# A change to a kernel

A Trainium2 kernel in Tile for eight cores. Each change is traced through the code before it is run; then its result is given, and at the end why.

## The inputs

From the reference program:

~~~python
kernel_name = 'mk_adaln_d1_jaxref_r4_572efa'
~~~

The reference program's inputs, by name, type and shape, before any split over the cores:

~~~text
L0_attn_x: bfloat16 [2, 2048, 256]
L0_attn_Wq: bfloat16 [256, 256]
L0_attn_bq: bfloat16 [256]
L0_attn_Wk: bfloat16 [256, 256]
L0_attn_bk: bfloat16 [256]
L0_attn_Wv: bfloat16 [256, 256]
L0_attn_bv: bfloat16 [256]
L0_attn_Wo: bfloat16 [256, 256]
L0_attn_bo: bfloat16 [256]
L0_ffn_w1: bfloat16 [8, 256, 128]
L0_ffn_b1: bfloat16 [8, 128]
L0_ffn_w2: bfloat16 [8, 128, 256]
L0_ffn_b2: bfloat16 [8, 256]
L0_ffn_centroids: bfloat16 [8, 256]
L0_ffn_w_route: bfloat16 [8, 256]
L0_c: bfloat16 [2, 256]
L0_wmod: bfloat16 [256, 1536]
~~~

## The kernel

This version passes the check below.

~~~python
from concourse import mybir, bass
from concourse.mybir import AxisListType, EngineType
from concourse.replica_groups import get_cc_xor_peer_info
F32 = mybir.dt.float32
BF = mybir.dt.bfloat16
A = mybir.AluOpType
ACT = mybir.ActivationFunctionType
def input_shard_spec():
    return {
        "L0_attn_x": ("core_a", ("core_b", "hbm"), None),
        "L0_c": ("core_a", None),
    }
def kernel(tc, ins, outs):
    nc = tc.nc
    V, S, P, T, SP = nc.vector, nc.scalar, nc.gpsimd, nc.tensor, nc.sync
    out = outs[0]
    groups = [list(range(8))]
    order = {EngineType.PE, EngineType.DVE, EngineType.Activation, EngineType.SP, EngineType.Pool}
    with (
        tc.sbuf_pool(name="k", bufs=1) as k,
        tc.sbuf_pool(name="w", bufs=2) as w,
        tc.psum_pool(name="ps", bufs=1) as ps,
    ):
        y = k.tile([128, 4, 256], BF, name="y")
        every = [k.tile([128, 8, 256], BF, name=f"every{t}") for t in range(4)]
        ov = out[:, :, :].rearrange("b (q p t) e -> p (b q) t e", q=4, p=128)
        with tc.manual_schedule(engines=order):
            x = k.tile([128, 4, 256], BF, name="x")
            xv = ins["L0_attn_x"][0, :, :].rearrange("(p t) e -> p t e", t=4)
            rowc = k.tile([2, 128], BF, name="rowc")
            rows = k.tile([12, 128], BF, name="rows")
            wm = k.tile([128, 2, 1536], BF, name="wm")
            wmv = ins["L0_wmod"][:, :].rearrange("(k p) n -> p k n", p=128)
            wk = k.tile([128, 2, 256], BF, name="wk")
            wv = k.tile([128, 2, 256], BF, name="wv")
            wq = k.tile([128, 2, 256], BF, name="wq")
            wo = k.tile([128, 2, 256], BF, name="wo")
            brow = k.tile([128, 512], BF, name="brow")
            w1 = k.tile([128, 8, 2, 128], BF, name="w1")
            w2 = k.tile([128, 8, 256], BF, name="w2")
            b2 = k.tile([128, 256], BF, name="b2")
            cen = k.tile([8, 256], BF, name="cen")
            wr = k.tile([8, 256], BF, name="wr")
            def wnat(n):
                return ins[n][:, :].rearrange("(c p) i -> p c i", p=128)
            def halves(n):
                return ins[n][:].rearrange("(k p) -> k p", p=128)
            dma = SP.dma_start
            dum = k.tile([128, 512], BF, name="dum")
            V.memset(dum[:], 0.0)
            ones = k.tile([128, 128], BF, name="ones")
            pid = nc.vector.partition_id()
            r0 = nc.vector.snap((pid // 4) * 4)
            V.memset(ones[:], 1.0)
            V.memset(brow[:], 0.0)
            V.memset(b2[:], 0.0)
            gpad = k.tile([128, 4, 128], BF, name="gpad")
            V.memset(gpad[:], 0.0)
            sel = k.tile([128, 128], BF, name="sel")
            V.memset(sel[:], 0.0)
            V.memset(sel[0:1, :], 1.0)
            dma(out=x[:, 0:2, :], in_=xv[:, 0:2, :])
            dma(out=rowc[:], in_=ins["L0_c"][:, :].rearrange("b (k p) -> (b k) p", p=128))
            dma(out=x[:, 2:4, :], in_=xv[:, 2:4, :])
            dma(out=wk[:], in_=wnat("L0_attn_Wk"))
            dma(out=wv[:], in_=wnat("L0_attn_Wv"))
            dma(out=wm[:, :, 0:512], in_=wmv[:, :, 0:512])
            dma(out=brow[0:1, 0:256], in_=ins["L0_attn_bk"][:].unsqueeze(0))
            dma(out=brow[32:33, 256:512], in_=ins["L0_attn_bv"][:].unsqueeze(0))
            dma(out=wq[:], in_=wnat("L0_attn_Wq"))
            dma(out=rows[0:2, :], in_=halves("L0_attn_bq"))
            dma(out=rows[2:4, :], in_=halves("L0_attn_bo"))
            dma(out=rows[4:12, :], in_=ins["L0_ffn_b1"][:, :])
            dma(out=wm[:, :, 512:1536], in_=wmv[:, :, 512:1536])
            dma(out=wo[:], in_=wnat("L0_attn_Wo"))
            dma(out=cen[:], in_=ins["L0_ffn_centroids"][:, :])
            dma(out=wr[:], in_=ins["L0_ffn_w_route"][:, :])
            dma(out=w2[:], in_=ins["L0_ffn_w2"][:, :, :].rearrange("e h d -> h e d"))
            for q in range(2):
                dma(out=b2[32 * q:32 * q + 4, :], in_=ins["L0_ffn_b2"][4 * q:4 * q + 4, :])
            dma(out=w1[:], in_=ins["L0_ffn_w1"][:, :, :].rearrange("e (p k) h -> p e k h", k=2))
            warm = k.tile([128, 1], F32, name="warm")
            S.activation(warm[:], ones[:, 0:1], ACT.Exp)
            ident = k.tile([128, 128], BF, name="ident")
            P.memset(ident[:], 0.0)
            P.affine_select(out=ident[:], in_=ident[:], compare_op=A.not_equal, fill=1.0, base=0,
                            pattern=[[-1, 128]], channel_multiplier=1)
            mhalf = k.tile([128, 4], F32, name="mhalf")
            P.memset(mhalf[:], -0.5)
            mask = k.tile([128, 8, 16], F32, name="mask")
            P.memset(mask[:], 1.0)
            P.affine_select(out=mask[:], in_=mask[:], compare_op=A.is_ge, fill=0.0, base=0,
                            pattern=[[-16, 8], [0, 16]], channel_multiplier=1)
            P.affine_select(out=mask[:], in_=mask[:], compare_op=A.is_ge, fill=0.0, base=15,
                            pattern=[[16, 8], [0, 16]], channel_multiplier=-1)
            selT = k.tile([64, 4, 128], BF, name="selT")
            P.memset(selT[:], 0.0)
            for base in (0, -32):
                P.affine_select(out=selT[:], in_=selT[:], compare_op=A.not_equal, fill=1.0, base=base,
                                pattern=[[-1, 4], [0, 128]], channel_multiplier=1)
            kvp = ps.tile([128, 512], F32, tag="m", bufs=2, name="kvp")
            idle = [kvp, True]
            def dummies(n, cols=256):
                for _ in range(n):
                    c = 512 if idle[1] else cols
                    T.matmul(idle[0][:, 0:c], dum[:, 0:128], dum[:, 0:c], start=idle[1], stop=False, skip_group_check=True)
                    idle[1] = False
            dummies(4, 512)
            def ln_stats(src, nt, nm, before_aggr=None, between=None, before_eps=None):
                st = w.tile([128, nt, 6], F32, name="st" + nm)
                mv = w.tile([128, nt, 2], F32, name="mv" + nm)
                for i in range(nt):
                    if i == 1 and between:
                        between()
                    V.bn_stats(st[:, i, :], src[:, i, :])
                if before_aggr:
                    before_aggr()
                for i in range(nt):
                    V.bn_aggr(mv[:, i, :], st[:, i, :])
                if before_eps:
                    before_eps()
                ve = w.tile([128, nt], F32, name="ve" + nm)
                V.tensor_scalar(ve[:], mv[:, :, 1], 1e-5, None, op0=A.add)
                rs = w.tile([128, nt], F32, name="rs" + nm)
                P.tensor_tensor(rs[:], ve[:], mhalf[:, 0:nt], op=A.pow)
                return mv, rs
            def norm(dst, src, mv, rs, i):
                V.tensor_scalar(dst[:, i, :], src[:, i, :], mv[:, i, 0:1], rs[:, i:i + 1], op0=A.subtract, op1=A.mult)
            hT = k.tile([128, 2, 512], BF, name="hT")
            aff1 = k.tile([128, 4], F32, name="aff1")
            ln, xns, kvs_, ems = {}, {}, {}, {}
            def norm1(t):
                xns[t] = k.tile([128, 1, 256], BF, name=f"xn{t}")
                mv, rs = ln[t // 2]
                V.tensor_scalar(xns[t][:, 0, :], x[:, t, :], mv[:, t % 2, 0:1], rs[:, t % 2:t % 2 + 1], op0=A.subtract, op1=A.mult)
            xps = {}
            def flip(t):
                xps[t] = ps.tile([128, 2, 128], BF, tag="tp", bufs=2, name="xp")
                for kk in range(2):
                    T.transpose(xps[t][:, kk, :], xns[t][:, 0, kk * 128:kk * 128 + 128], ident[:])
            def modulate(t):
                sl = slice(t * 128, t * 128 + 128)
                for kk in range(2):
                    if t % 2:
                        S.activation(hT[:, kk, sl], xps[t][:, kk, :], ACT.Identity, bias=aff1[:, kk:kk + 1], scale=aff1[:, 2 + kk:3 + kk])
                    else:
                        V.tensor_scalar(hT[:, kk, sl], xps[t][:, kk, :], aff1[:, 2 + kk:3 + kk], aff1[:, kk:kk + 1], op0=A.mult, op1=A.add)
            def mod_mm(chunks, nm, step=1):
                n = len(chunks) * 2
                mp = ps.tile([128, n, 2], F32, tag="m", bufs=2, name="mp" + nm)
                for j in range(n):
                    base = chunks[j // 2] * 256
                    cols = slice(base + (j % 2) * 128, base + (j % 2) * 128 + 128) if step == 1 else slice(base + j % 2, base + 256, 2)
                    for kk in range(2):
                        T.matmul(mp[:, j, :], wm[:, kk, cols], shl[:, kk, :], start=(kk == 0), stop=(kk == 1))
                return mp
            cTp = ps.tile([128, 2], BF, tag="m", bufs=2, name="cTp")
            T.transpose(cTp[:], rowc[:], ident[0:2, 0:2])
            cT = k.tile([128, 2], F32, name="cT")
            th = k.tile([128, 2], F32, name="th")
            ln[0] = ln_stats(x[:, 0:2, :], 2, "a0", lambda: V.tensor_copy(cT[:], cTp[:]))
            S.activation(th[:], cT[:], ACT.Tanh, scale=0.5)
            s2 = k.tile([128, 2], F32, name="s2")
            shl = k.tile([128, 2, 2], BF, name="shl")
            V.scalar_tensor_tensor(s2[:], th[:], 1.0, cT[:], op0=A.add, op1=A.mult)
            def mid_a():
                V.tensor_copy(shl[:, :, 0], s2[:])
            def mid_b():
                V.tensor_tensor(shl[:, :, 1], s2[:], shl[:, :, 0], op=A.subtract)
            ln[1] = ln_stats(x[:, 2:4, :], 2, "a1", mid_b, mid_a, lambda: norm1(0))
            norm1(1)
            wkvT = k.tile([128, 2, 512], BF, name="wkvT")
            dummies(4)
            for i, wt in enumerate((wk, wv)):
                tp = ps.tile([128, 2, 256], BF, tag="AB"[i], bufs=2, name="tpkv")
                for c in range(2):
                    for kk in range(2):
                        T.transpose(tp[:, kk, c * 128:c * 128 + 128], wt[:, c, kk * 128:kk * 128 + 128], ident[:])
                S.copy(wkvT[:, :, i * 256:i * 256 + 256], tp[:])
            dummies(1)
            mpa = mod_mm((0, 1), "a")
            flip(0)
            dummies(1)
            flip(1)
            m_a = k.tile([128, 4], F32, name="m_a")
            V.tensor_reduce(m_a[:], mpa[:], axis=AxisListType.X, op=A.add)
            V.tensor_scalar(aff1[:, 2:4], m_a[:, 2:4], 0.5, 1.0, op0=A.mult, op1=A.add)
            V.tensor_scalar(aff1[:, 0:2], m_a[:, 0:2], 0.5, None, op0=A.mult)
            modulate(0)
            norm1(2)
            norm1(3)
            allst = k.tile([128, 8, 66], BF, name="allst")
            exchange = tc.collective(replica_groups=groups, shared_outs=[allst[:]], sems=1)
            cc = exchange.__enter__()
            Vt = k.tile([128, 4, 256], BF, name="Vt")
            Rt = k.tile([128, 4, 256], BF, name="Rt")
            Et = k.tile([128, 4, 256], BF, name="Et")
            def state(t):
                for src in (Rt, Et):
                    for g in range(2):
                        gs = slice(g * 128, g * 128 + 128)
                        T.matmul(kvp[:, gs], Vt[:, t, gs], src[:, t, gs], start=False, stop=False, skip_group_check=True)
                    for g in range(2):
                        gs = slice(g * 128, g * 128 + 128)
                        T.matmul(kvp[:, 256 + g:257 + g], src[:, t, gs], ones[:, 0:1], start=False, stop=(t == 3 and src is Et), skip_group_check=True)
            def project_bias(b):
                kv = [ps.tile([128, 2, 256], F32, tag=tag, bufs=2, name="kv" + tag) for tag in "AB"]
                for t in (b, b + 2):
                    kvs_[t] = [kv[0][:, t // 2, :], kv[1][:, t // 2, :]]
                for i in range(2):
                    T.matmul(kv[i][:], ones[32 * i:32 * i + 32, :], brow[32 * i:32 * i + 32, i * 256:i * 256 + 256].unsqueeze(1).to_broadcast([32, 2, 256]), start=True, stop=False, skip_group_check=True)
            def project(t):
                for i in range(2):
                    for kk in range(2):
                        T.matmul(kvs_[t][i], hT[:, kk, t * 128:t * 128 + 128], wkvT[:, kk, i * 256:i * 256 + 256], start=False, stop=(kk == 1), skip_group_check=True)
            ems = {}
            def feat_min(t):
                ems[t] = w.tile([128, 256], BF, name="em")
                V.tensor_scalar(ems[t][:], kvs_[t][0], 0.0, None, op0=A.min)
            def feat_max(t):
                V.tensor_scalar(Rt[:, t, :], kvs_[t][0], 0.0, None, op0=A.max)
            def feat_act(t):
                S.copy(Vt[:, t, :], kvs_[t][1])
                S.activation(Et[:, t, :], ems[t][:], ACT.Exp)
            t1 = k.tile([128, 2, 512], BF, name="t1")
            QT = k.tile([128, 2, 512], BF, name="QT")
            mone = k.tile([128, 1], F32, name="mone")
            P.memset(mone[:], -1.0)
            wqT = k.tile([128, 2, 256], BF, name="wqT")
            rcol = k.tile([128, 12], F32, name="rcol")
            bq1 = k.tile([128, 2], F32, name="bq1")
            eqs, qps = {}, {}
            tpq_ = []
            def q_weights():
                tpq = ps.tile([128, 2, 256], BF, tag="m", bufs=2, name="tpq")
                tpq_.append(tpq)
                for c in range(2):
                    for kk in range(2):
                        T.transpose(tpq[:, kk, c * 128:c * 128 + 128], wq[:, c, kk * 128:kk * 128 + 128], ident[:])
            def q_bias():
                rowT = ps.tile([128, 12], BF, tag="m", bufs=2, name="rowT")
                T.transpose(rowT[:], rows[:], ident[0:12, 0:12])
                rowT_.append(rowT)
            rowT_ = []
            def q_bias2():
                S.copy(rcol[:], rowT_[0][:])
                P.tensor_scalar(bq1[:], rcol[:, 0:2], 1.0, None, op0=A.add)
            def q_mm(h):
                hs = slice(h * 256, h * 256 + 256)
                for c in range(2):
                    qps[h, c] = ps.tile([128, 256], F32, tag=("tp", "B")[h], bufs=2, name="qp")
                    for kk in range(2):
                        T.matmul(qps[h, c][:], wqT[:, kk, c * 128:c * 128 + 128], hT[:, kk, hs], start=(kk == 0), stop=(kk == 1))
            def q_evac(h, c):
                hs = slice(h * 256, h * 256 + 256)
                if c == 0:
                    S.activation(t1[:, 0, hs], qps[h, 0][:], ACT.Identity, bias=bq1[:, 0:1])
                else:
                    V.tensor_scalar(t1[:, 1, hs], qps[h, 1][:], bq1[:, 1:2], None, op0=A.add)
            def q_min(h):
                hs = slice(h * 256, h * 256 + 256)
                eqs[h] = w.tile([128, 2, 256], BF, name="eq")
                V.tensor_scalar(eqs[h][:], t1[:, :, hs], 1.0, None, op0=A.min)
            def q_exp(h):
                hs = slice(h * 256, h * 256 + 256)
                S.activation(eqs[h][:], eqs[h][:], ACT.Exp, bias=mone[:])
            def q_max(h):
                hs = slice(h * 256, h * 256 + 256)
                V.tensor_tensor(QT[:, :, hs], t1[:, :, hs], eqs[h][:], op=A.max)
            woT = k.tile([128, 2, 256], BF, name="woT")
            dga = k.tile([128, 2, 128], BF, name="dga")
            dgb = k.tile([128, 2, 128], BF, name="dgb")
            wos = k.tile([128, 2, 256], BF, name="wos")
            aff2 = k.tile([128, 4], F32, name="aff2")
            m_r = k.tile([128, 4, 2], F32, name="m_r")
            gab = k.tile([128, 2, 2], F32, name="gab")
            sgn = k.tile([128, 2, 2], F32, name="sgn")
            gboc = k.tile([128, 2], F32, name="gboc")
            def mod_gates():
                mp = ps.tile([128, 4, 2], F32, tag="m", bufs=2, name="mpg")
                for j in range(4):
                    base = (2, 5)[j // 2] * 256 + (j % 2) * 128
                    for kk in range(2):
                        T.matmul(mp[:, j, :], wm[:, kk, base:base + 128], shl[:, kk, :], start=(kk == 0), stop=(kk == 1))
                return mp
            def mod_gates2(mp):
                V.tensor_reduce(m_r[:, 0:2].rearrange("p a b -> p (a b)"), mp[:], axis=AxisListType.X, op=A.add)
                g = m_r[:, 0:2, :]
                P.tensor_scalar(sgn[:], g, 0.0, 0.5, op0=A.is_ge, op1=A.subtract)
                P.tensor_tensor(gab[:], sgn[:], g, op=A.mult)
                P.tensor_scalar(gab[:], gab[:], 2.0, 0.5, op0=A.mult, op1=A.max)
                P.tensor_tensor(gab[:], gab[:], sgn[:], op=A.mult)
                P.tensor_tensor(wos[:], wo[:], gab[:, 0, :].unsqueeze(2).to_broadcast([128, 2, 256]), op=A.mult)
            def mod_ffn():
                mp = ps.tile([128, 4, 2], F32, tag="m", bufs=2, name="mpf")
                for j in range(4):
                    base = (3, 4)[j // 2] * 256
                    for kk in range(2):
                        T.matmul(mp[:, j, :], wm[:, kk, base + j % 2:base + 256:2], shl[:, kk, :], start=(kk == 0), stop=(kk == 1))
                return mp
            def mod_ffn2(mp):
                V.tensor_reduce(m_r[:, 2:4].rearrange("p a b -> p (a b)"), mp[:], axis=AxisListType.X, op=A.add)
            def aff2_cols():
                P.tensor_scalar(aff2[:, 0:2], m_r[:, 2, :], 0.5, None, op0=A.mult)
                P.tensor_scalar(aff2[:, 2:4], m_r[:, 3, :], 0.5, 1.0, op0=A.mult, op1=A.add)
            def diag(dst, cols):
                P.tensor_tensor(dst[:], ident[:].unsqueeze(1).to_broadcast([128, 2, 128]), cols.unsqueeze(2).to_broadcast([128, 2, 128]), op=A.mult)
            tpo_ = []
            def wo_T_mm():
                tpo = ps.tile([128, 2, 256], BF, tag="B", bufs=2, name="tpo")
                tpo_.append(tpo)
                for c in range(2):
                    for kk in range(2):
                        T.transpose(tpo[:, kk, c * 128:c * 128 + 128], wos[:, c, kk * 128:kk * 128 + 128], ident[:])
            gb = k.tile([128, 256], F32, name="gb")
            def gb_rows():
                gbp = ps.tile([128, 256], F32, tag="B", bufs=2, name="gbp")
                for c in range(2):
                    T.matmul(gbp[:, c * 128:c * 128 + 128], ones[:], dgb[:, c, :], start=True, stop=True)
                S.copy(gb[:], gbp[:])
            w2g = k.tile([128, 8, 256], BF, name="w2g")
            b2g = k.tile([128, 256], BF, name="b2g")
            def w2_gate(lo, hi):
                for e in range(lo, hi):
                    P.tensor_tensor(w2g[:, e, :], w2[:, e, :], gb[:], op=A.mult)
            csq = k.tile([8, 256], F32, name="csq")
            css = k.tile([8, 1], F32, name="css")
            crn = k.tile([8, 1], F32, name="crn")
            cn = k.tile([8, 256], BF, name="cn")
            rT = k.tile([128, 2, 16], BF, name="rT")
            def router1():
                S.activation(csq[:], cen[:], ACT.Square, accum_out=css[:])
                P.tensor_scalar(css[:], css[:], 1e-24, None, op0=A.max)
                P.tensor_tensor(crn[:], css[:], mhalf[0:8, 0:1], op=A.pow)
            def router2():
                tpr = ps.tile([128, 2, 16], BF, tag="tp", bufs=2, name="tpr")
                for kk in range(2):
                    T.transpose(tpr[:, kk, 0:8], wr[:, kk:256:2], ident[0:8, 0:8])
                    T.transpose(tpr[:, kk, 8:16], cn[:, kk:256:2], ident[0:8, 0:8])
                S.copy(rT[:], tpr[:])
            project_bias(0)
            dummies(1)
            modulate(1)
            project(0)
            q_bias()
            feat_min(0)
            feat_max(0)
            feat_act(0)
            q_bias2()
            flip(2)
            project_bias(1)
            flip(3)
            project(1)
            modulate(2)
            modulate(3)
            feat_min(1)
            feat_max(1)
            feat_act(1)
            project(2)
            mpg = mod_gates()
            mod_gates2(mpg)
            state(0)
            project(3)
            feat_min(2)
            feat_max(2)
            feat_act(2)
            state(1)
            q_weights()
            P.tensor_tensor(gboc[:], rcol[:, 2:4], gab[:, 0, :], op=A.mult)
            feat_min(3)
            feat_max(3)
            feat_act(3)
            S.copy(wqT[:], tpq_[0][:])
            state(2)
            state(3)
            q_mm(0)
            q_mm(1)
            diag(dga, gboc[:])
            st = k.tile([128, 66], BF, name="kvst")
            for q in range(4):
                qs = slice(q * 32, q * 32 + 32)
                o = st[qs, 0:64].rearrange("p (g d) -> p g d", g=2)
                i_ = kvp[qs, 0:256].rearrange("p (g d) -> p g d", g=2)[:, :, q * 32:q * 32 + 32]
                V.tensor_copy(o, i_)
            V.tensor_copy(st[:, 64:66], kvp[:, 256:258])
            (recv,) = cc.sems
            inc = cc.remote_dma_broadcast_einops(allst[:], st[:], remote_sem=recv, repeat="R p f -> S p R f")
            cc.wait_inc(recv, inc, acquire=[allst[:]])
            exchange.__exit__(None, None, None)
            idle[:] = [ps.tile([128, 512], F32, tag="m", bufs=2, name="zeros"), True]
            q_evac(0, 0)
            q_evac(0, 1)
            mpf = mod_ffn()
            q_evac(1, 0)
            q_min(0)
            q_exp(0)
            q_evac(1, 1)
            wo_T_mm()
            S.copy(woT[:], tpo_[0][:])
            acc = []
            for h in range(2):
                ac = ps.tile([128, 2, 256], F32, tag="A", bufs=2, name=f"acc{h}")
                acc.append(ac)
                for i in range(2):
                    T.matmul(ac[:, i, :], ident[:], x[:, h + 2 * i, :], start=(i == 0), stop=False, skip_group_check=True)
                    for c in range(2):
                        T.matmul(ac[:, i, c * 128:c * 128 + 128], ones[:], dga[:, c, :], start=False, stop=False, skip_group_check=True)
            dummies(3)
            ksb = k.tile([128, 2, 8], BF, name="ksb")
            kss = k.tile([128, 2], F32, name="kss")
            V.tensor_reduce(kss[:], allst[:, bass.ds(r0, 4), 64:66].rearrange("p r f -> p f r"), axis=AxisListType.X, op=A.add)
            q_min(1)
            q_exp(1)
            V.tensor_tensor(ksb[:], kss[:].unsqueeze(2).to_broadcast([128, 2, 8]),
                            mask[:, :, 0].unsqueeze(1).to_broadcast([128, 2, 8]), op=A.mult)
            q_max(0)
            dps = []
            def den_mm(h):
                dp = ps.tile([128, 2, 16], F32, tag="m", bufs=2, name="dp")
                dps.append(dp)
                for i in range(2):
                    t = 2 * h + i
                    for g in range(2):
                        T.matmul(dp[:, i, g * 8:g * 8 + 8], QT[:, g, t * 128:t * 128 + 128], ksb[:, g, :], start=True, stop=True)
            den_mm(0)
            kvs = k.tile([128, 2, 32], F32, name="kvs")
            V.tensor_reduce(kvs[:].rearrange("p g d -> p (g d)"), allst[:, bass.ds(r0, 4), 0:64].rearrange("p r f -> p f r"), axis=AxisListType.X, op=A.add)
            kvb = k.tile([128, 2, 4, 32], BF, name="kvb")
            m32 = mask[:].rearrange("p (q a) d -> p q (a d)", a=2)
            P.tensor_tensor(kvb[:].rearrange("p g q d -> p g (q d)").rearrange("p g (q d) -> p g q d", q=4), kvs[:].unsqueeze(2).to_broadcast([128, 2, 4, 32]), m32.unsqueeze(1).to_broadcast([128, 2, 4, 32]), op=A.mult)
            mod_ffn2(mpf)
            diag(dgb, gab[:, 1, :])
            router1()
            aff2_cols()
            dummies(5)
            des, drs, Zs, zps = [], [], [], []
            def den1(h):
                de = w.tile([128, 2, 16], F32, name="de")
                V.tensor_scalar(de[:], dps[h][:], 1e-6, None, op0=A.add)
                des.append(de)
            def den2(h):
                dr = w.tile([128, 2, 16], F32, name="dr")
                V.reciprocal(dr[:], des[h][:])
                drs.append(dr)
            def den3(h):
                Z = w.tile([128, 2, 16, 16], BF, name="Z")
                Zs.append(Z)
                (V.tensor_copy if h == 0 else S.copy)(Z[:, 0], drs[h][:, 0].unsqueeze(2).to_broadcast([128, 16, 16]))
                S.copy(Z[:, 1], drs[h][:, 1].unsqueeze(2).to_broadcast([128, 16, 16]))
            def zmm(h):
                zp = ps.tile([128, 2, 256], F32, tag="B", bufs=2, name="zp")
                zps.append(zp)
                for i in range(2):
                    for g in range(2):
                        T.matmul(zp[:, g, i * 128:i * 128 + 128], Zs[h][:, i, g * 8:g * 8 + 8].rearrange("p h d -> p (h d)"), ident[:], start=True, stop=True)
            M = k.tile([128, 2, 256], BF, name="M")
            mp = ps.tile([128, 2, 256], F32, tag="tp", bufs=2, name="mprod")
            den1(0)
            den2(0)
            den3(0)
            for g in range(2):
                T.matmul(mp[:, g, :], kvb[:, g].rearrange("p q d -> p (q d)"), woT[:, g, :], start=True, stop=True)
            S.copy(M[:], mp[:])
            S.activation(warm[:], QT[:, 1, 0:1], ACT.Gelu)
            q_max(1)
            zmm(0)
            den_mm(1)
            gb_rows()
            def attend1(t):
                i = t % 2
                qz = w.tile([128, 2, 128], BF, name="qz", bufs=4)
                V.tensor_tensor(qz[:], zps[t // 2][:, :, i * 128:i * 128 + 128], QT[:, :, t * 128:t * 128 + 128], op=A.mult)
                return qz
            def attend2(t, qz):
                for g in range(2):
                    T.matmul(acc[t % 2][:, t // 2, :], qz[:, g, :], M[:, g, :], start=False, stop=False, skip_group_check=True)
            sts, mvs, ves, rss, nms, xn2 = {}, {}, {}, {}, {}, {}
            def ln_a(t):
                sts[t] = w.tile([128, 6], F32, name="st2", bufs=4)
                V.bn_stats(sts[t][:], acc[t % 2][:, t // 2, :])
            def ln_b(t):
                mvs[t] = w.tile([128, 2], F32, name="mv2", bufs=4)[:] if t < 2 else mv23[:, t - 2, :]
                V.bn_aggr(mvs[t], sts[t][:])
            def ln_c(t):
                ves[t] = w.tile([128, 1], F32, name="ve2", bufs=4)
                V.tensor_scalar(ves[t][:], mvs[t][:, 1:2], 1e-5, None, op0=A.add)
                rss[t] = w.tile([128, 1], F32, name="rs2", bufs=4)
                P.tensor_tensor(rss[t][:], ves[t][:], mhalf[:, 0:1], op=A.pow)
            nm3 = k.tile([128, 1], F32, name="nm3")
            mv23 = k.tile([128, 2, 2], F32, name="mv23")
            def ln_c23():
                ve = w.tile([128, 2], F32, name="ve23", bufs=1)
                rs = w.tile([128, 2], F32, name="rs23", bufs=1)
                V.tensor_scalar(ve[:], mv23[:, :, 1], 1e-5, None, op0=A.add)
                P.tensor_tensor(rs[:], ve[:], mhalf[:, 0:2], op=A.pow)
                for t in (2, 3):
                    rss[t] = rs[:, t - 2:t - 1]
            def ln_d(t):
                xn2[t] = w.tile([128, 256], BF, name="xn2", bufs=4)
                if t < 2:
                    nms[t] = w.tile([128, 1], F32, name="nm2", bufs=2)
                    V.scalar_tensor_tensor(nms[t][:], mvs[t][:, 0:1], -1.0, rss[t][:], op0=A.mult, op1=A.mult)
                    S.activation(xn2[t][:], acc[t][:, 0, :], ACT.Identity, bias=nms[t][:], scale=rss[t][:])
                elif t == 3:
                    V.scalar_tensor_tensor(nm3[:], mvs[t][:, 0:1], -1.0, rss[t], op0=A.mult, op1=A.mult)
                    S.activation(xn2[t][:], acc[1][:, 1, :], ACT.Identity, bias=nm3[:], scale=rss[t])
                else:
                    V.tensor_scalar(xn2[t][:], acc[0][:, 1, :], mvs[t][:, 0:1], rss[t], op0=A.subtract, op1=A.mult)
            dummies(3)
            qz0 = attend1(0)
            qz1 = attend1(1)
            attend2(0, qz0)
            attend2(1, qz1)
            V.tensor_scalar(cn[:], cen[:], crn[:], None, op0=A.mult)
            router2()
            ln_a(0)
            den1(1)
            ln_b(0)
            den2(1)
            ln_c(0)
            ln_a(1)
            den3(1)
            ln_b(1)
            ln_c(1)
            dummies(2)
            zmm(1)
            w2_gate(0, 4)
            h2T = k.tile([128, 2, 512], BF, name="h2T")
            xp2 = {}
            def flip2(t):
                h = t // 2
                if h not in xp2:
                    xp2[h] = [ps.tile([128, 256], BF, tag="tp", bufs=2, name="xp2") for _ in range(2)]
                for kk in range(2):
                    T.transpose(xp2[h][kk][:, (t % 2) * 128:(t % 2) * 128 + 128], xn2[t][:, kk:256:2], ident[:])
            def modulate2(h, kk):
                sl = slice(h * 256, h * 256 + 256)
                if kk:
                    S.activation(h2T[:, 1, sl], xp2[h][1][:], ACT.Identity, bias=aff2[:, 1:2], scale=aff2[:, 3:4])
                else:
                    V.tensor_scalar(h2T[:, 0, sl], xp2[h][0][:], aff2[:, 2:3], aff2[:, 0:1], op0=A.mult, op1=A.add)
            ges = [k.tile([128, 8, 256], BF, name=f"ge{h}") for h in range(2)]
            TAG = ["tp", "tp", "m", "tp", "m", "m", "m", "m"] + ["tp", "tp", "B", "m", "tp", "m", "tp", "m"]
            def up(h, e):
                sl = slice(h * 256, h * 256 + 256)
                hp = ps.tile([128, 256], F32, tag=TAG[8 * h + e], bufs=2, name="hp")
                for kk in range(2):
                    T.matmul(hp[:], w1[:, e, kk, :], h2T[:, kk, sl], start=(kk == 0), stop=(kk == 1))
                S.activation(ges[h][:, e, :], hp[:], ACT.Gelu, bias=rcol[:, 4 + e:5 + e])
            def route_sq(h):
                sl = slice(h * 256, h * 256 + 256)
                sq = w.tile([128, 2, 256], BF, name="sq")
                V.tensor_tensor(sq[:], h2T[:, :, sl], h2T[:, :, sl], op=A.mult)
                return sq
            def route_mm(h, sq):
                lp = ps.tile([128, 2, 17], F32, tag="m", bufs=2, name="lp")
                for i in range(2):
                    t = 2 * h + i
                    for kk in range(2):
                        T.matmul(lp[:, i, 0:16], h2T[:, kk, t * 128:t * 128 + 128], rT[:, kk, :], start=(kk == 0), stop=(kk == 1))
                    for kk in range(2):
                        T.matmul(lp[:, i, 16:17], sq[:, kk, i * 128:i * 128 + 128], ones[:, 0:1], start=(kk == 0), stop=(kk == 1))
                return lp
            def route_rn(lp):
                ss = w.tile([128, 2], F32, name="ss")
                V.tensor_scalar(ss[:], lp[:, :, 16], 1e-24, None, op0=A.max)
                rn = w.tile([128, 2], F32, name="rn")
                P.tensor_tensor(rn[:], ss[:], mhalf[:, 0:2], op=A.pow)
                lps = w.tile([128, 2, 16], F32, name="lps")
                V.tensor_copy(lps[:], lp[:, :, 0:16])
                return lps, rn
            def route2(h, lp, rn, between=None):
                L = w.tile([128, 2, 8], F32, name="L")
                m8 = w.tile([128, 2, 8], F32, name="m8")
                for i in range(2):
                    V.scalar_tensor_tensor(L[:, i, :], lp[:, i, 8:16], rn[:, i:i + 1], lp[:, i, 0:8], op0=A.mult, op1=A.add)
                if between:
                    between()
                for i in range(2):
                    V.max(m8[:, i, :], L[:, i, :])
                mk = w.tile([128, 2, 8], F32, name="mk")
                mid = w.tile([128, 2], F32, name="mid")
                V.tensor_tensor(mid[:], m8[:, :, 0], m8[:, :, 1], op=A.add)
                V.tensor_tensor(mk[:], L[:], m8[:, :, 1:2].to_broadcast([128, 2, 8]), op=A.is_ge)
                dd = w.tile([128, 2, 8], F32, name="dd")
                V.scalar_tensor_tensor(dd[:], mid[:].unsqueeze(2).to_broadcast([128, 2, 8]), -0.5, L[:], op0=A.mult, op1=A.add)
                return dd, mk
            def route_tanh(dd):
                gt = w.tile([128, 2, 8], F32, name="gt")
                S.activation(gt[:], dd[:], ACT.Tanh)
                return gt
            def route3(h, gt, mk):
                gu = w.tile([128, 2, 8], F32, name="gu")
                gs_ = w.tile([128, 2], F32, name="gsum")
                for i in range(2):
                    V.scalar_tensor_tensor(gu[:, i, :], gt[:, i, :], 1.0, mk[:, i, :], op0=A.add, op1=A.mult, accum_out=gs_[:, i:i + 1])
                gr = w.tile([128, 2], F32, name="gr")
                V.reciprocal(gr[:], gs_[:])
                V.tensor_tensor(gpad[:, 2 * h:2 * h + 2, 0:64].rearrange("p t (q z) -> p t q z", q=2)[:, :, :, 0:4],
                                gu[:].rearrange("p t (q z) -> p t q z", q=2),
                                gr[:].unsqueeze(2).unsqueeze(3).to_broadcast([128, 2, 2, 4]), op=A.mult)
            def gbias(h):
                gTp = ps.tile([128, 2, 128], BF, tag="m", bufs=2, name="gTp")
                for i in range(2):
                    T.transpose(gTp[:, i, :], gpad[:, 2 * h + i, :], ident[:])
                gT = w.tile([128, 2, 128], BF, name="gT")
                V.tensor_copy(gT[:], gTp[:])
                return gT
            def gates(t, gT, tag="B"):
                gps = [ps.tile([128, 4, 128], F32, tag=tag, bufs=2, name="gp") for _ in range(2)]
                for j in range(4):
                    for q in range(2):
                        rs = slice(32 * q, 32 * q + 32)
                        T.matmul(gps[q][:, j, :], selT[rs, j, :], gT[rs, t % 2, :], start=True, stop=True)
                return gps
            def gated(t, q, gps, act=False):
                hg = w.tile([128, 4, 128], BF, name="hg", bufs=6)
                g = gps[q]
                if act:
                    g = w.tile([128, 4, 128], BF, name="gcp", bufs=4)
                    S.copy(g[:], gps[q][:])
                V.tensor_tensor(hg[:], g[:], ges[t // 2][:, 4 * q:4 * q + 4, (t % 2) * 128:(t % 2) * 128 + 128], op=A.mult)
                return hg
            def down(t, q, hg):
                a = acc[t % 2][:, t // 2, :]
                for j in range(4):
                    T.matmul(a, hg[:, j, :], w2g[:, 4 * q + j, :], start=False, stop=(q == 1 and j == 3), skip_group_check=True)
            def downb(t, gT):
                T.matmul(acc[t % 2][:, t // 2, :], gT[:, t % 2, :], b2g[:], start=False, stop=False, skip_group_check=True)
            def finish(t):
                S.copy(y[:, t, :], acc[t % 2][:, t // 2, :])
            dummies(4)
            ln_d(0)
            qz2 = attend1(2)
            ln_d(1)
            qz3 = attend1(3)
            flip2(0)
            attend2(2, qz2)
            flip2(1)
            attend2(3, qz3)
            modulate2(0, 0)
            modulate2(0, 1)
            dummies(2)
            ln_a(2)
            dummies(1)
            up(0, 0)
            ln_a(3)
            ln_b(2)
            ln_b(3)
            ln_c23()
            up(0, 1)
            sq0 = route_sq(0)
            up(0, 2)
            up(0, 3)
            lp0 = route_mm(0, sq0)
            rn0 = route_rn(lp0)
            idle[:] = [ps.tile([128, 512], F32, tag="B", bufs=2, name="zeros2"), True]
            ln_d(3)
            ln_d(2)
            up(0, 4)
            up(0, 5)
            dummies(2)
            flip2(3)
            flip2(2)
            modulate2(1, 1)
            dd0, mk0 = route2(0, *rn0, between=lambda: modulate2(1, 0))
            up(0, 6)
            w2_gate(4, 7)
            gt0 = route_tanh(dd0)
            up(0, 7)
            sq1 = route_sq(1)
            up(1, 0)
            route3(0, gt0, mk0)
            up(1, 1)
            up(1, 2)
            lp1 = route_mm(1, sq1)
            dummies(3)
            rn1 = route_rn(lp1)
            w2_gate(7, 8)
            P.tensor_tensor(b2g[:], b2[:], gb[:], op=A.mult)
            gT0 = gbias(0)
            up(1, 3)
            up(1, 4)
            gp = gates(0, gT0)
            hs = []
            dd1, mk1 = route2(1, *rn1, between=lambda: hs.append(gated(0, 0, gp)))
            h00 = hs[0]
            h01 = gated(0, 1, gp, act=True)
            up(1, 5)
            up(1, 6)
            gt1 = route_tanh(dd1)
            route3(1, gt1, mk1)
            gp = gates(1, gT0)
            h10 = gated(1, 0, gp)
            down(0, 0, h00)
            up(1, 7)
            h11 = gated(1, 1, gp, act=True)
            down(0, 1, h01)
            downb(0, gT0)
            finish(0)
            dma(out=ov[:, 0, 0, :], in_=y[:, 0, :])
            gT1 = gbias(1)
            down(1, 0, h10)
            gp = gates(2, gT1)
            h20 = gated(2, 0, gp)
            h21 = gated(2, 1, gp, act=True)
            down(1, 1, h11)
            downb(1, gT0)
            finish(1)
            S.dma_start(out=ov[:, 0, 1, :], in_=y[:, 1, :])
            gp = gates(3, gT1, tag="tp")
            h30 = gated(3, 0, gp)
            h31 = gated(3, 1, gp, act=True)
            downb(2, gT1)
            down(2, 0, h20)
            down(2, 1, h21)
            finish(2)
            S.dma_start(out=ov[:, 0, 2, :], in_=y[:, 2, :])
            downb(3, gT1)
            down(3, 0, h30)
            down(3, 1, h31)
            finish(3)
            S.dma_start(out=ov[:, 0, 3, :], in_=y[:, 3, :])
        pieces = [(0, 0, 128), (1, 0, 64), (1, 64, 128), (2, 0, 64), (2, 64, 128), (3, 0, 64), (3, 64, 128)]
        with tc.collective(replica_groups=groups, shared_outs=[e[:] for e in every], sems=len(pieces)) as cc:
            for arm in tc.SwitchCoreId([EngineType.Pool, EngineType.SP], n=128):
                me = arm.logical % 8
                if me == 0:
                    cc.wait_entry_barrier(synchronizes=[e[:] for e in every])
                    tot = sum(bin(get_cc_xor_peer_info(arm.logical, r).peer_dma_mask).count("1") for r in range(1, 8))
                    for n, (t, lo, hi) in enumerate(pieces):
                        cc.wait_inc(cc.sems[n], tot, acquire=[every[t][lo:hi]])
                        SP.dma_start(out=ov[lo:hi, 1:8, t, :], in_=every[t][lo:hi, 1:8, :])
                else:
                    peer = get_cc_xor_peer_info(arm.logical, me)
                    for n, (t, lo, hi) in enumerate(pieces):
                        cc.remote_dma(every[t][lo:hi, me, :], y[lo:hi, t, :], remote_sem=cc.sems[n], pid=peer.peer_pid,
                                      routing_id=peer.peer_routing_id, dma_engine_mask=peer.peer_dma_mask)
~~~

## The check

Each version is built for the chip and then run in the instruction-level simulator with its race detector on. The run must end, and the outputs must be finite and agree with the reference within bounds. A version can fail by a data race, a semaphore race, a deadlock, NaN or inf, wrong values, a read of memory that it has not written, or a refusal by the build. The simulator fills memory that was never written with NaN and refuses most reads of bytes that still belong to an earlier tile. Tile gives a tile its slot at its first write; tiles of one tag take their slots in the order in which the code first writes them, while other ready work may be reordered; a deadlock over slots is found when the kernel is built.

## Change 1, to the kernel above

~~~diff
--- before.py
+++ after.py
@@ -76,9 +76,9 @@
             dma(out=cen[:], in_=ins["L0_ffn_centroids"][:, :])
             dma(out=wr[:], in_=ins["L0_ffn_w_route"][:, :])
             dma(out=w2[:], in_=ins["L0_ffn_w2"][:, :, :].rearrange("e h d -> h e d"))
-            for q in range(2):
-                dma(out=b2[32 * q:32 * q + 4, :], in_=ins["L0_ffn_b2"][4 * q:4 * q + 4, :])
             dma(out=w1[:], in_=ins["L0_ffn_w1"][:, :, :].rearrange("e (p k) h -> p e k h", k=2))
+            for q in range(4):
+                dma(out=b2[32 * q:32 * q + 2, :], in_=ins["L0_ffn_b2"][2 * q:2 * q + 2, :])
             warm = k.tile([128, 1], F32, name="warm")
             S.activation(warm[:], ones[:, 0:1], ACT.Exp)
             ident = k.tile([128, 128], BF, name="ident")
@@ -93,11 +93,11 @@
                             pattern=[[-16, 8], [0, 16]], channel_multiplier=1)
             P.affine_select(out=mask[:], in_=mask[:], compare_op=A.is_ge, fill=0.0, base=15,
                             pattern=[[16, 8], [0, 16]], channel_multiplier=-1)
-            selT = k.tile([64, 4, 128], BF, name="selT")
+            selT = k.tile([128, 2, 128], BF, name="selT")
             P.memset(selT[:], 0.0)
-            for base in (0, -32):
+            for base in (0, -32, -64, -96):
                 P.affine_select(out=selT[:], in_=selT[:], compare_op=A.not_equal, fill=1.0, base=base,
-                                pattern=[[-1, 4], [0, 128]], channel_multiplier=1)
+                                pattern=[[-1, 2], [0, 128]], channel_multiplier=1)
             kvp = ps.tile([128, 512], F32, tag="m", bufs=2, name="kvp")
             idle = [kvp, True]
             def dummies(n, cols=256):
@@ -596,13 +596,17 @@
                     V.scalar_tensor_tensor(gu[:, i, :], gt[:, i, :], 1.0, mk[:, i, :], op0=A.add, op1=A.mult, accum_out=gs_[:, i:i + 1])
                 gr = w.tile([128, 2], F32, name="gr")
                 V.reciprocal(gr[:], gs_[:])
-                V.tensor_tensor(gpad[:, 2 * h:2 * h + 2, 0:64].rearrange("p t (q z) -> p t q z", q=2)[:, :, :, 0:4],
-                                gu[:].rearrange("p t (q z) -> p t q z", q=2),
-                                gr[:].unsqueeze(2).unsqueeze(3).to_broadcast([128, 2, 2, 4]), op=A.mult)
+                V.tensor_tensor(gpad[:, 2 * h:2 * h + 2, :].rearrange("p t (q z) -> p t q z", q=4)[:, :, :, 0:2],
+                                gu[:].rearrange("p t (q z) -> p t q z", q=4),
+                                gr[:].unsqueeze(2).unsqueeze(3).to_broadcast([128, 2, 4, 2]), op=A.mult)
             def gbias(h):
+                return gbias_copy(gbias_mm(h))
+            def gbias_mm(h):
                 gTp = ps.tile([128, 2, 128], BF, tag="m", bufs=2, name="gTp")
                 for i in range(2):
                     T.transpose(gTp[:, i, :], gpad[:, 2 * h + i, :], ident[:])
+                return gTp
+            def gbias_copy(gTp):
                 gT = w.tile([128, 2, 128], BF, name="gT")
                 V.tensor_copy(gT[:], gTp[:])
                 return gT
@@ -610,9 +614,29 @@
                 gps = [ps.tile([128, 4, 128], F32, tag=tag, bufs=2, name="gp") for _ in range(2)]
                 for j in range(4):
                     for q in range(2):
+                        r = 64 * q + 32 * (j // 2)
+                        rs = slice(r, r + 32)
+                        T.matmul(gps[q][:, j, :], selT[rs, j % 2, :], gT[rs, t % 2, :], start=True, stop=True)
+                return gps
+            def gates_half(gT):
+                gps = [ps.tile([128, 2, 2, 128], F32, tag=tag, bufs=2, name="gp") for tag in ("B", "B", "tp", "tp")]
+                for j in range(2):
+                    for q in range(4):
                         rs = slice(32 * q, 32 * q + 32)
-                        T.matmul(gps[q][:, j, :], selT[rs, j, :], gT[rs, t % 2, :], start=True, stop=True)
+                        T.matmul(gps[q][:, :, j, :], selT[rs, j, :], gT[rs, :, :], start=True, stop=True)
                 return gps
+            def gates_copy(g):
+                gc = w.tile([128, 2, 2, 128], BF, name="gcp", bufs=4)
+                S.copy(gc[:], g[:])
+                return gc
+            def gated_half(t, q, g):
+                hg = w.tile([128, 2, 128], BF, name="hg2", bufs=8)
+                V.tensor_tensor(hg[:], g[:, t % 2], ges[t // 2][:, 2 * q:2 * q + 2, (t % 2) * 128:(t % 2) * 128 + 128], op=A.mult)
+                return hg
+            def down_half(t, q, hg):
+                a = acc[t % 2][:, t // 2, :]
+                for j in range(2):
+                    T.matmul(a, hg[:, j, :], w2g[:, 2 * q + j, :], start=False, stop=(q == 3 and j == 1), skip_group_check=True)
             def gated(t, q, gps, act=False):
                 hg = w.tile([128, 4, 128], BF, name="hg", bufs=6)
                 g = gps[q]
@@ -694,31 +718,36 @@
             h10 = gated(1, 0, gp)
             down(0, 0, h00)
             up(1, 7)
+            down(0, 1, h01)
+            gTp1 = gbias_mm(1)
+            gT1 = gbias_copy(gTp1)
             h11 = gated(1, 1, gp, act=True)
-            down(0, 1, h01)
             downb(0, gT0)
             finish(0)
             dma(out=ov[:, 0, 0, :], in_=y[:, 0, :])
-            gT1 = gbias(1)
             down(1, 0, h10)
-            gp = gates(2, gT1)
-            h20 = gated(2, 0, gp)
-            h21 = gated(2, 1, gp, act=True)
+            downb(1, gT0)
+            gh = gates_half(gT1)
+            hh = {}
+            gc = {}
+            for q in range(2):
+                hh[2, q] = gated_half(2, q, gh[q])
+                gc[q + 2] = gates_copy(gh[q + 2])
             down(1, 1, h11)
-            downb(1, gT0)
             finish(1)
             S.dma_start(out=ov[:, 0, 1, :], in_=y[:, 1, :])
-            gp = gates(3, gT1, tag="tp")
-            h30 = gated(3, 0, gp)
-            h31 = gated(3, 1, gp, act=True)
+            for q in range(2, 4):
+                hh[2, q] = gated_half(2, q, gc[q])
+            for q in range(4):
+                hh[3, q] = gated_half(3, q, gh[q] if q < 2 else gc[q])
             downb(2, gT1)
-            down(2, 0, h20)
-            down(2, 1, h21)
+            for q in range(4):
+                down_half(2, q, hh[2, q])
             finish(2)
             S.dma_start(out=ov[:, 0, 2, :], in_=y[:, 2, :])
             downb(3, gT1)
-            down(3, 0, h30)
-            down(3, 1, h31)
+            for q in range(4):
+                down_half(3, q, hh[3, q])
             finish(3)
             S.dma_start(out=ov[:, 0, 3, :], in_=y[:, 3, :])
         pieces = [(0, 0, 128), (1, 0, 64), (1, 64, 128), (2, 0, 64), (2, 64, 128), (3, 0, 64), (3, 64, 128)]
~~~

### Trace

1. The diff in order.
 - DMA hunk: the `b2` load moves behind `w1` and becomes four loads of two rows, at partitions 0, 32, 64, 96.
 - `selT` changes from `[64, 4, 128]` to `[128, 2, 128]`, filled by four `affine_select` calls.
 - `route3`: `gpad` is written in four blocks of 32 columns, two experts each.
 - `gbias` is split into `gbias_mm` (tag "m") and `gbias_copy`.
 - `gates` picks row slices by `r = 64 * q + 32 * (j // 2)`, still into two PSUM tiles.
 - New: `gates_half` (tags "B","B","tp","tp"), `gates_copy` ("gcp"), `gated_half` ("hg2", 8 buffers), `down_half`.
 - The tail: `gates(0)` and `gates(1)` remain; tokens 2 and 3 use the half versions; `gT1` is formed earlier and `downb(1, gT0)` moves ahead of `down(1, 1)`.

2. `b2` and `gpad`: do expert numbers still agree? `V.memset(b2[:], 0.0)` covers all 128 rows. For q=0 the load puts experts 0,1 at rows 0,1; for q=1, experts 2,3 at 32,33; for q=3, experts 6,7 at 96,97. `route3` splits `gu` as `(q z)` with q=4, z=2, and 128 columns as four blocks of 32, so expert 2q+z lands in column 32q+z. `gbias` transposes that to the same row of `gT`. `downb` contracts all 128 rows, and the unused rows hold zeros on both sides. The bias sum is right.

3. `selT`: for base -64 the compared value is p - 64 - j, zero at p = 64 + j for j in 0,1, where 1.0 is filled. The other bases give p = j, 32+j and 96+j. `P.memset` has written the rest. The first dimension has 128 partitions, and slices start at 0, 32, 64 or 96, the starts that the Trainium skill's TensorE page allows for row tiles. Legal and written.

4. `gates` values: q=0, j=0 uses rows 0..31, `selT[.., 0, :]`, expert 0. q=0, j=2 uses r=32, column 0, expert 2. q=1, j=3 uses r = 64+32 = 96, column 1, expert 7. In general the expert is 4q+j, as `gated` and `down` expect with `ges[..][:, 4 * q:4 * q + 4]`. Arithmetic is correct.

5. `gates` banks: which row tile writes which bank? A tile `[128, 4, 128]` F32 is 2048 bytes, one bank; call them G0 and G1. The issue order is:
 - j=0: rows 0-31 to G0, rows 64-95 to G1.
 - j=1: rows 0-31 to G0, rows 64-95 to G1.
 - j=2: rows 32-63 to G0, rows 96-127 to G1.
 - j=3: the same two again.
 In the code before the change `rs = slice(32 * q, 32 * q + 32)`, so each bank received one row tile only, rows 0-31 into G0 and rows 32-63 into G1. Now G0 is written by row tile 0 and by row tile 32, and G1 by 64 and 96.

6. Does anything hold the j=2 write to G0 until the j=1 write to G0 has ended? Between them on the tensor queue stands only the rows 64-95 matmul into G1. The Trainium skill, page "TensorE: Matmul & The Clock Gate", states that matmuls on distinct row groups run concurrently, starting about 4 ns apart, while a 128-column stream takes over 50 ns. They start in order, but they overlap. The columns differ (128..255 against 256..383), yet the bank and all four quadrants are the same. The page "PSUM — Partial Sum Buffer" states that different row tiles may not access one PSUM bank at the same time, that software must synchronise them, and that such a pair was measured to raise the collision error at four or more fp32 columns. Here each matmul writes 128 columns.

7. Could the generated synchronisation close step 6? Both are TensorE instructions; between two of these Tile gives queue order only, which does not suffice across row tiles. No wait on another engine lies between j=1 and j=2: both operands, `selT` and `gT0`, are ready once j=0 starts, and `start=True` on each only clears bits. The suspicion stands, and it occurs for `gates(0, gT0)` and again for `gates(1, gT0)`.

8. `project_bias` as a comparison within the kernel: it writes kv[0] from rows 0-31 and kv[1] from rows 32-63, and afterwards `project` writes with all 128 rows, which share the row groups of the bias matmul. The row tiles there are not disjoint, so they cannot run side by side. That pattern differs from step 5.

9. `gates_half`: tile `[128, 2, 2, 128]` F32 is 2048 bytes, a bank. q=0..3 uses rows 32q and writes only `gps[q]`, so each bank has one row tile. The output `gps[q][:, :, j, :]` is 2×128 = 256 columns, as is the moving `gT[rs, :, :]`. The second `start=True` clears bits, not data. Clean.

10. Slots. "B": the `gates(1)` tiles are released by V in `h10` and by the S copy in `h11`; neither waits on `gates_half`. "tp": the last holders are `up(1, 4)` and `up(1, 6)`, released by the Gelu on S. "m": `gTp1` follows `up(1, 5)` and `up(1, 7)`, both read by S earlier. On V the order is `h10`, `gT1` copy, `h11`; the copy needs transposes that follow `down(0, 1)` on T, which needs only `h01`. No cycle.

11. SBUF tags: "gcp" receives `h01`, `h11`, then two from `gates_copy`, four uses of 1024 bytes with four buffers. "hg2" is used eight times with eight buffers, 512 bytes each, 4096 bytes added; `selT` shrinks by 512. Growth is small.

12. `gated_half`: for q<2 the first input is PSUM and the second SBUF; for q≥2 both are SBUF starting at partition 0. Only one PSUM input each, and no GpSimd access to PSUM. `down_half` uses `w2g[:, 2 * q + j, :]`, experts 0..7 in turn, with stop at q=3, j=1. Moving `downb(1, gT0)` forward keeps it in the same accumulation, without `start`.

13. Weighing: values, slots, shapes and waits close. What remains is two row tiles writing one bank in `gates`, with no order but the queue, on every schedule. The forecast is a PSUM bank conflict reported as a data race; a pass would need the check not to treat row tiles as concurrent.

Verdict before the run: it fails with a data race (chance of passing: 22 in 100).

### Result

The version failed with a data race.

~~~text
concourse.bass_interp.WorkerRaceCondition: Worker process crashed during simulation: 1 (exit code 1), 2 (exit code 1), 3 (exit code 1), 4 (exit code 1), 5 (exit code 1), 6 (exit code 1), 7 (exit code 1), 8 (exit code 1)
Worker 1 raised bass_rust.PsumBankConflict: PSUM bank conflict (core 0): PE WRITE(gp_770) and the earlier PE WRITE(gp_770) both use PSUM bank 5, partitions 0-31, and nothing orders them: the earlier instruction is PE instruction #490 and engine PE is only synchronized with PE instructions through #476. PSUM collision: two Tensor Engine matmuls from different row tiles (stationary operands at SBUF partitions 0 and 32, tiling mode 32x128) write the same PSUM bank quadrant (partitions 0-127 and 0-127) without ordering. The PE array runs different row tiles of one tiling mode concurrently; on trn2 [cut]
Prior Instruction I-774 :  PE Matmult out=[dt.float32@gp_770_set+128:[[512, 128], [1, 128]]] in=[dt.bfloat16@gT_760_set:[[256, 32], [1, 128]], dt.bfloat16@selT_172_set+128:[[256, 32], [1, 128]]] start_tensor_calc=True stop_tensor_calc=True tile_size=(32, 128) tile_position=(0, 0) ldweights=False  layer=timed_kernel
Current Instruction I-776 :  PE Matmult out=[dt.float32@gp_770_set+256:[[512, 128], [1, 128]]] in=[dt.bfloat16@gT_760_set+8192:[[256, 32], [1, 128]], dt.bfloat16@selT_172_set+8192:[[256, 32], [1, 128]]] start_tensor_calc=True stop_tensor_calc=True tile_size=(32, 128) tile_position=(32, 0) ldweights=False  layer=timed_kernel
Prior Instruction Traceback:
File "kernel.py", line 708, in kernel
gp = gates(0, gT0)
File "kernel.py", line 619, in gates
T.matmul(gps[q][:, j, :], selT[rs, j % 2, :], gT[rs, t % 2, :], start=True, stop=True)
~~~

## Trying a fix

Steps 5 and 6 found it: I-774 (`gates`, j=1, `tile_position=(0, 0)`) and I-776 (`tile_position=(32, 0)`, hence j=2) write `gp_770`, bank 5. Each `gates` bank needs one row tile; four `selT` columns allow 64-row contractions without summing two experts.

~~~diff
--- before.py
+++ after.py
@@ -94,8 +94,9 @@
             P.affine_select(out=mask[:], in_=mask[:], compare_op=A.is_ge, fill=0.0, base=15,
                             pattern=[[16, 8], [0, 16]], channel_multiplier=-1)
-            selT = k.tile([128, 2, 128], BF, name="selT")
+            selT = k.tile([128, 4, 128], BF, name="selT")
             P.memset(selT[:], 0.0)
-            for base in (0, -32, -64, -96):
-                P.affine_select(out=selT[:], in_=selT[:], compare_op=A.not_equal, fill=1.0, base=base,
+            for m in range(4):
+                sc = slice(2 * (m % 2), 2 * (m % 2) + 2)
+                P.affine_select(out=selT[:, sc, :], in_=selT[:, sc, :], compare_op=A.not_equal, fill=1.0, base=-32 * m,
                                 pattern=[[-1, 2], [0, 128]], channel_multiplier=1)
             kvp = ps.tile([128, 512], F32, tag="m", bufs=2, name="kvp")
@@ -615,7 +616,6 @@
                 for j in range(4):
                     for q in range(2):
-                        r = 64 * q + 32 * (j // 2)
-                        rs = slice(r, r + 32)
-                        T.matmul(gps[q][:, j, :], selT[rs, j % 2, :], gT[rs, t % 2, :], start=True, stop=True)
+                        rs = slice(64 * q, 64 * q + 64)
+                        T.matmul(gps[q][:, j, :], selT[rs, j, :], gT[rs, t % 2, :], start=True, stop=True)
                 return gps
             def gates_half(gT):
@@ -624,5 +624,5 @@
                     for q in range(4):
                         rs = slice(32 * q, 32 * q + 32)
-                        T.matmul(gps[q][:, :, j, :], selT[rs, j, :], gT[rs, :, :], start=True, stop=True)
+                        T.matmul(gps[q][:, :, j, :], selT[rs, 2 * (q % 2) + j, :], gT[rs, :, :], start=True, stop=True)
                 return gps
             def gates_copy(g):
~~~

Each `gates` bank now receives only rows 0-63 or only rows 64-127. Column j of `selT` is one at row 64q + 32(j // 2) + j % 2 alone within that half, so expert 4q+j is selected; `gates_half` takes the matching column pair. `selT` grows by 512 bytes per partition. The remaining risks are the 64-row tiles and a fault in the tail that the early stop hid; both look small, so a pass is likely. Chance of passing: 86 in 100.

The patched version passed the check.

The run confirms that the patched version passes in the simulator; it was not run on a chip. The patch cures the fault: each `gates` bank has one row tile, and no wait was added. It gives up the 32-row contractions in `gates` and the smaller `selT`; the four-block layout and the half versions of the tail stay. The `selT` and `gates_half` hunks were not tested alone.

## Why change 1 failed

The rule that decides is on the Trainium skill's page "PSUM — Partial Sum Buffer": different row tiles may not write one bank at the same time, and software must order them; disjoint columns do not help.

Before the change `rs = slice(32 * q, 32 * q + 32)` gave each bank one row tile, so queue order was enough.

The fault is real on the chip too: that page reports the collision error for such pairs at four or more fp32 columns per matmul.

The trace in hindsight. The forecast was right. Steps 5 to 7 decided it.

A phrase in step 10 is false: `down(0, 1)` "needs only `h01`". It also reads `w2g[:, 4:8]`, written on Pool by `w2_gate(4, 7)` and `w2_gate(7, 8)`. No cycle follows, since those Pool writes do not depend on `gates_half`.

Step 7's second occurrence, `gates(1, gT0)`, was not reached, as the first pair stopped the simulation; the patched version's `gates` has neither. The patched version keeps the tiles, tags, row slices and order of `gates_half` and changes only which column of `selT` it reads, so its pass supports steps 9 to 12, apart from step 11's smaller `selT`, in the simulator.

To carry over. When a change alters which SBUF rows feed a small-K matmul, list for each PSUM bank the row tiles that write it; two disjoint row tiles of one tiling mode that write the same 32-partition quadrant of one bank, with only tensor-queue order between them, can collide, even at disjoint columns.
